# A change to a kernel

A Trainium2 kernel in raw Bass. Each change is traced through the code before it is run; then its result is given, and at the end why.

## The inputs

The reference program's inputs, by name, type and shape:

~~~text
x: float32 [16, 128, 128]
ctx_1024: float32 [16, 128, 128]
fside_BxS2_0: float32 [16, 128]
itok_BxS2_0_7: int32 [16, 128]
mask_BxS2_bf0: bool [16, 128]
L0_attn_w_qkv: float32 [128, 384]
L0_attn_w_out: float32 [128, 128]
L0_xattn_Wq: float32 [128, 128]
L0_xattn_Wk_b: float32 [8, 128, 128]
L0_xattn_Wv_b: float32 [8, 128, 128]
L0_xattn_Wo: float32 [128, 128]
L0_xattn_bo: float32 [128]
L0_ffn_in_proj_w: float32 [384, 128]
L0_ffn_in_proj_b: float32 [384]
L0_ffn_out_proj_w: float32 [128, 128]
L0_ffn_out_proj_b: float32 [128]
L0_ffn_ln1_g: float32 [128]
L0_ffn_ln1_b: float32 [128]
L0_ffn_ln2_g: float32 [128]
L0_ffn_ln2_b: float32 [128]
L0_ffn_wg: float32 [128, 8]
L0_ffn_w1: float32 [8, 128, 512]
L0_ffn_b1: float32 [8, 512]
L0_ffn_w2: float32 [8, 512, 128]
L0_ffn_b2: float32 [8, 128]
~~~

## The kernel

This version passes the check below. Parts that the changes do not touch are left out, as marked.

~~~python
import numpy as np
import concourse.bass as bass
from concourse import mybir
from contextlib import ExitStack
B, S, D = 16, 128, 128
H, HD = 16, 8
NBUCKET = 8
MH, MHD = 4, 32
E, FF = 8, 512
CAP = B * S // E
EPS = 1e-5
MASKED = float(2 ** 100)
QUADS = 4
T = 2 * B
PERIODS = range(-4, T + 7)
Y0_STATS, Y0_ROWS, Y0_TURN = 20, 21, 22
def live(t):
    return 0 <= t < T
SORT_TILES = 23
SORT_GROUP = 4
SORT_GROUPS = 6
SORT_FROM = 6
def sort_group(p):
    return p - SORT_FROM if 0 <= p - SORT_FROM < SORT_GROUPS else None
def tiles_of(i):
    return range(SORT_GROUP * i, min(SORT_GROUP * (i + 1), SORT_TILES))
def decoder_kernel(nc, x, ctx, fside, fsideT, itokT, pad, padT, w_qkv, w_out, wq, wkv, wo, bo,
                   inw, inb, inb_v, ow, ob, g1, be1, g2, be2, wg, w1t, b1t, w2, b2,
                   c_ident, c_ident_bf, c_heads, c_causal, c_samepos, c_before, c_rank,
                   c_batchof, c_pick_expert, c_sort, ctx_sorted, kv_sorted, mask_rows, out):
    f32, f32r, bf16 = mybir.dt.float32, mybir.dt.float32r, mybir.dt.bfloat16
    ALU, ACT, AX = mybir.AluOpType, mybir.ActivationFunctionType, mybir.AxisListType
    FC = FF // 128
    nloads = [0]
    NPOS = S // B
    st = ExitStack()
    with st:
# ... lines 38 to 42 left out
        w_out_sb = sb("w_out_sb", [128, 2, D])
        wq_sb = sb("wq_sb", [128, D])
        wkv_sb = sb("wkv_sb", [128, NBUCKET, 2 * D])
        bo_rows = sb("bo_rows", [128, D])
        inw_sb = sb("inw_sb", [128, 3 * D])
        inb_col = sb("inb_col", [128, 3])
        inb_rows = sb("inb_rows", [128, D])
        ones32 = sb("ones32", [128, MHD])
        ow_sb = sb("ow_sb", [128, D])
        ob_rows = sb("ob_rows", [128, D])
        ln_rows = sb("ln_rows", [128, 4, D])
        wg_sb = sb("wg_sb", [128, E])
        w1t_sb = sb("w1t_sb", [128, E, FC, D])
        w2_sb = sb("w2_sb", [128, E, FC, D])
        b1t_sb = sb("b1t_sb", [128, FC, E])
        b2_sb = sb("b2_sb", [E, D])
        ident = sb("ident", [128, 128])
        causal = sb("causal", [128, 2, QUADS, 128], bf16)
        ident_bf = sb("ident_bf", [128, 128], bf16)
        samepos = sb("samepos", [128, 128], bf16)
        before = sb("before", [128, 128], bf16)
        ones_bf = sb("ones_bf", [128, 128], bf16)
        rank = sb("rank", [128, B, E])
        batchof = sb("batchof", [128, B])
# ... lines 67 to 75 left out
        tk = sb("tk", [128, B, S])
        tq = sb("tq", [128, B])
        pad_words = sb("pad_words", [128, B, S // 4], mybir.dt.int32)
        padT_words = sb("padT_words", [128, B // 4], mybir.dt.int32)
# ... lines 80 to 91 left out
        xn = sb("xn", [128, D])
        xnT = sb("xnT", [128, S])
        kv_sb = sb("kv_sb", [128, B, 2 * D])
        mexp = sb("mexp", [128, E, D])
# ... lines 96 to 104 left out
        ofT = sb("ofT", [128, S])
# ... lines 106 to 134 left out
        y1 = tk[:, :, :]
        vM = ctx_sb[:, :, :]
        prod = pT[:, :, :, :, :].rearrange("p u j r q -> p u (j r q)")[:, :, 0:E * D]\
            .rearrange("p u (e d) -> p u e d", e=E)
        cblk = p_sb[:, 0, :, :, :].rearrange("p j r k -> p (j r) k")
        pick_expert = sb("pick_expert", [E, E, 128])
        pick_all = sb("pick_all", [E, 128])
# ... lines 142 to 148 left out
        def over_wkv(n, *dims):
            used[0] += n
            part = spare[:, used[0] - n:used[0]]
            return part.rearrange("p (a b) -> p a b", b=dims[0]) if dims else part
        lg, r_a, r_b = (over_wkv(B * E, E) for _ in range(3))
        r_m, r_s = over_wkv(B), over_wkv(B)
        gate = over_wkv(B)
        kept = over_wkv(B * E, E)
        keptT = over_wkv(128)
        crep = over_wkv(D)
        b1w2 = over_wkv(E * D, D)
        keptT_bf = sb("keptT_bf", [128, 128], bf16)
        pick_bf = sb("pick_bf", [128, B, E], bf16)
        ps = st.enter_context(nc.psum_tensor("ps", [128, 8, 512], f32))
        bank = [ps[:, i, :] for i in range(8)]
        quad = [b.rearrange("p (r k) -> p r k", r=QUADS) for b in bank]
# ... lines 165 to 171 stand in the diff
            masks_out masks_in_0 masks_in_1 masks_in_2 masks_in_3
            stored m_done m_copied cb_done b1w2_ready crep_done
            crep_copied st_step mv_step ve_ready rs_ready y0_ready y0_biased f_xT_done f_xT_copied
            q_done k_done qT_ready k_ready v_done v_ready f_s_low f_s_high f_max_low f_max_high f_mT_done f_mT_copied f_sT
# ... lines 176 to 181 left out
        kvs_stored = [s["kvs_even_stored"], s["kvs_odd_stored"]]
        kv_in = [s[f"kv_in_{i}"] for i in range(B // 2)]
# ... lines 184 to 186 left out
        def bcast(v):
            return v.unsqueeze(2).broadcast_to([128, B, E])
# ... lines 189 to 196 left out
        def _(sp):
            sp.dma_start(x_sb[:, 0:1, :], x[0:1].rearrange("b s d -> s b d")).then_inc(s["x_in"], 16)
            sp.dma_start(w_qkv_sb[:, :], w_qkv).then_inc(s["wqkv_in"], 16)
            sp.dma_start(x_sb[:, 1:4, :], x[1:4].rearrange("b s d -> s b d")).then_inc(s["x_more_in"], 16)
            sp.dma_start(x_sb[:, 4:B, :], x[4:B].rearrange("b s d -> s b d")).then_inc(s["x_rest_in"], 16)
            sp.dma_start(w_out_sb[:, 0, :], w_out).then_inc(s["attn_w_in"], 16)
            sp.dma_start(ctx_sb[:, :, :], ctx.rearrange("b s d -> s b d")).then_inc(s["ctx_in"], 16)
# ... lines 204 to 235 stand in the diff
                for a in range(2):
                    sp.dma_start(mask_rows[a, :, 4 * i:4 * i + 4, :], both_masks[:, a, 4 * i:4 * i + 4, :])\
                      .then_inc(s["masks_out"], 16)
            def masks_by_group(i):
                sp.wait_ge(s["masks_out"], 32 * i + 32)
                if i == 3:
                    for g in range(QUADS):
                        sp.wait_ge(sT_done[g], B + 4)
                for a in range(2):
                    rows = mask_rows[a, :, 4 * i:4 * i + 4, :].rearrange("(c r) b k -> r c (b k)", r=32)
                    for g in range(QUADS):
                        sp.dma_start(masks[i][group(g), a].rearrange("r c b k -> r c (b k)"), rows)\
                          .then_inc(masks_in[i], 16)
# ... lines 249 to 254 stand in the diff
            sp.dma_start(srt[:, SORT_GROUP:SORT_TILES, :], rows[:, SORT_GROUP:]).then_inc(s["sorted_rest_in"], 16)
            for i in range(SORT_GROUPS):
                n = len(tiles_of(i))
                sp.wait_ge(s["kvs_copied"], 2 * i + 2)
                rows = kv_sorted[512 * i:512 * i + 128 * n].rearrange("(t p) n -> p t n", p=128)
# ... lines 260 to 277 stand in the diff
                  .then_inc(s["stored"], 16)
            sp.wait_ge(s["stored"], 16 * (B // 2))
        @block.vector
        def _(dve):
            dve.memset(zeros, 0.0).then_inc(s["zeros_ready"], 1)
            dve.memset(minus_half[:, :], -0.5).then_inc(s["ones_ready"], 1)
            dve.memset(half16[:, :], -0.5).then_inc(s["ones_ready"], 1)
            dve.memset(ones32[:, :], 1.0).then_inc(s["ones_ready"], 1)
            dve.memset(ones_bf[:, :], 1.0).then_inc(s["ones_ready"], 1)
            dve.memset(m_pad[:, :], 0.0).then_inc(s["ones_ready"], 1)
            dve.memset(vaug, 0.0).then_inc(s["ones_ready"], 1)
            pairs = vaug.rearrange("p u h c -> p (u h c)").rearrange("p (m c) -> p m c", c=64)
            dve.wait_ge(s["ones_ready"], 6)
            dve.memset(pairs[:, :, 8:9], 1.0).then_inc(s["ones_ready"], 1)
            dve.memset(pairs[:, :, 56:57], 1.0).then_inc(s["ones_ready"], 1)
            def negative_pick():
                dve.wait_ge(s["consts_in"], 48)
                dve.tensor_copy(negsel[:, :, :], heads[:, 1, :].unsqueeze(2).broadcast_to([128, QUADS, S]))\
                   .then_inc(s["ones_ready"], 1)
            def scale_wq():
                dve.wait_ge(s["wqkv_in"], 16)
                dve.tensor_scalar(w_qkv_sb[:, 0:D], w_qkv_sb[:, 0:D], HD ** -0.5, None, ALU.mult)\
                   .then_inc(s["wq_ready"], 1)
            def norm_stats(t):
# ... lines 302 to 307 left out
                if t >= B:
                    dve.wait_ge(s["resid_done"], t - B + 1)
                dve.bn_stats(stats[:, :], x_sb[:, t % B, :]).then_inc(s["bn_step"], 1)
            def norm_aggregate(t):
                dve.wait_ge(s["bn_step"], 2 * t + 1)
                if t >= 1:
                    dve.wait_ge(s["xn_ready"], t)
                dve.bn_aggr(mv[:, :], stats[:, :]).then_inc(s["bn_step"], 1)
            def norm_variance(t):
                dve.wait_ge(s["bn_step"], 2 * t + 2)
                if t >= 1:
                    dve.wait_ge(s["pow_done"], t)
                dve.tensor_scalar(veps[:, :], mv[:, 1:2], EPS, None, ALU.add).then_inc(s["veps_ready"], 1)
            def norm_rows(t):
                dve.wait_ge(s["pow_done"], t + 1)
                if t >= 1:
                    dve.wait_ge(s["xT_done"], t)
                dve.tensor_scalar(xn[:, :], x_sb[:, t % B, :], mv[:, 0:1], rstd[:, :],
                                  ALU.subtract, ALU.mult).then_inc(s["xn_ready"], 1)
            def spread(dst, rows):
                return dve.tensor_tensor(dst, rows.unsqueeze(1).broadcast_to([128, QUADS, S]),
# ... lines 329 to 361 left out
                                  rden[:, :].unsqueeze(2).broadcast_to([128, H, HD]),
                                  ALU.mult).then_inc(s["o_ready"], 1)
            def residual(t):
                if t >= B:
# ... lines 366 to 372 stand in the diff
                dve.wait_ge(s["sort_step"], 1)
                dve.tensor_tensor(hotT, itok_f.unsqueeze(2).broadcast_to([128, B, NBUCKET]),
                                  bucket_no.unsqueeze(1).broadcast_to([128, B, NBUCKET]), ALU.is_equal)\
                   .then_inc(s["counting"], 1)
                dve.wait_ge(s["counting"], 1)
                dve.tensor_reduce(over[:, :, 0], hotT.rearrange("p b e -> p e b"), AX.X, ALU.add)\
# ... lines 379 to 381 left out
            def bucket_slots():
                done = [2]
                def settle(ins):
                    done[0] += 1
                    ins.then_inc(s["sort_step"], 1)
                    dve.wait_ge(s["sort_step"], done[0])
# ... lines 388 to 390 left out
                settle(dve.tensor_reduce(ntiles, over, AX.X, ALU.add))
                settle(dve.tensor_tensor(earlier, ntiles.unsqueeze(1).broadcast_to([128, NBUCKET, NBUCKET]),
                                         before_e, ALU.mult))
                settle(dve.tensor_reduce(first, earlier, AX.X, ALU.add))
                settle(dve.tensor_tensor(beyond, first, ntiles, ALU.add))
                settle(dve.tensor_scalar(first, first, 128.0, None, ALU.mult))
                settle(dve.tensor_tensor(spot, counted[:, 0:128].rearrange("p (b e) -> p b e", e=NBUCKET),
                                         first.unsqueeze(1).broadcast_to([128, B, NBUCKET]), ALU.add))
                settle(dve.tensor_tensor(spot, spot, hotT, ALU.mult))
                settle(dve.tensor_reduce(slot_f, spot, AX.X, ALU.add))
# ... lines 401 to 403 left out
                settle(dve.tensor_reduce(bucket_f, passed, AX.X, ALU.add))
                dve.tensor_scalar(tile_bucket[:, :], bucket_f, float(NBUCKET - 1), None, ALU.min)\
                   .then_inc(s["buckets_ready"], 1)
            def pad_masks():
                dve.wait_ge(s["times_in"], 64)
                dve.tensor_scalar(negpad, pad_words[:, :, :].bitcast(mybir.dt.uint8), MASKED, -MASKED,
                                  ALU.mult, ALU.add).then_inc(s["negpad_ready"], 1)
                dve.tensor_scalar(negpadT[:, :], padT_words[:, :].bitcast(mybir.dt.uint8), MASKED, -MASKED,
                                  ALU.mult, ALU.add).then_inc(s["negpad_ready"], 1)
                dve.wait_ge(s["negpad_ready"], 2)
            def cross_masks(b):
                dve.scalar_tensor_tensor(xmask[:, b, :], tk[:, b, :], tq[:, b:b + 1], negpad[:, b, :],
                                         ALU.is_le, ALU.mult).then_inc(s["xmask_ready"], 1)
                dve.tensor_scalar(xmaskT[:, b, :], tk[:, b, :], tq[:, b:b + 1], negpadT[:, b:b + 1],
                                  ALU.is_ge, ALU.mult).then_inc(s["xmaskT_ready"], 1)
            def y0_stats(b):
                dve.wait_ge(s["resid_done"], B + b + 1)
                dve.bn_stats(st16[:, b, :], x_sb[:, b, :]).then_inc(s["st_step"], 1)
            def y0_variance(b):
# ... lines 423 to 425 left out
                dve.tensor_scalar(ve16[:, b:b + 1], mv16[:, b:b + 1, 1], EPS, None, ALU.add)\
# ... lines 427 to 431 left out
            for p in PERIODS:
# ... lines 433 to 438 left out
                if live(p + 1):
                    maxima(p + 1)
                if live(p + 2) and p != -1:
                    keys_by_head(p + 2)
                if live(p + 4) and p != -1:
                    norm_stats(p + 4)
                if live(p - 2):
                    divide(p - 2)
                if live(p + 4) and p != -1:
# ... lines 448 to 451 left out
                if live(p - 3):
                    residual(p - 3)
                if p == T:
                    dve.wait_ge(s["ffn_w_in"], 16 * nloads[0])
                    dve.tensor_scalar(inw_sb[:, 0:D], inw_sb[:, 0:D], MHD ** -0.5, None, ALU.mult)\
                        .then_inc(s["w_ffq_ready"], 1)
                    dve.tensor_scalar(inb_col[:, 0:1], inb_col[:, 0:1], MHD ** -0.5, None, ALU.mult)\
                        .then_inc(s["w_ffq_ready"], 1)
                if live(p + 1):
# ... lines 461 to 463 left out
                if live(p + 4) and p != -1:
# ... lines 465 to 473 left out
                if 0 <= p - Y0_ROWS < B:
                    y0_rows(p - Y0_ROWS)
                if p == B - 4:
# ... lines 477 to 486 stand in the diff
                   .then_inc(s["k_ready"], 1)
            def mha_values(i):
                dve.wait_ge(s["v_done"], i + 1)
                dve.tensor_tensor(vM[:, 4 * i:4 * i + 4, :], quad[6 if i == 0 else 2],
                                  inb_rows[:, :].unsqueeze(1).broadcast_to([128, QUADS, D]), ALU.add)\
# ... lines 492 to 522 left out
            def pair_variance(b, k):
# ... lines 524 to 527 left out
                dve.tensor_scalar(ve16[:, b - 1:b + 1], mv16[:, b - 1:b + 1, 1], EPS, None, ALU.add)\
# ... lines 529 to 533 left out
            def z_rows(b, k, bias, dst, done):
                dve.wait_ge(s["rs_ready"], B + k * (B // 2) + b // 2 + 1)
                dve.wait_ge(s["w_ready"], B * k + b + 1)
                dve.scalar_tensor_tensor(dst[:, b, :], z16[:, b, :], rs16[:, b:b + 1], bias, ALU.mult, ALU.add)\
                   .then_inc(s[done], 1)
            for b in range(B + 3):
                if b < B:
                    dve.wait_ge(s["y0_biased"], b + 1)
                    dve.wait_ge(s["f_proj_done"], b + 1)
                    dve.tensor_tensor(z16[:, b, :], y0[:, b, :], bank[b % 3][:, 0:D], ALU.add)\
                        .then_inc(s["z_ready"], 1)
                if b >= 3:
                    z_rows(b - 3, 0, ln_rows[:, 1, :], y1, "y1_ready")
                if b < B:
                    z_stats(b, 0)
                if 2 <= b < B + 2:
                    z_scaled(b - 2, 0, ln_rows[:, 0, :])
# ... lines 551 to 557 left out
            logits = bank[6][:, 0:B * E].rearrange("p (b e) -> p b e", e=E)
# ... lines 559 to 562 left out
            route(dve.tensor_tensor(r_b[:, :, :], r_b[:, :, :], rank[:, :, :], ALU.mult))
# ... lines 564 to 566 left out
            route(dve.tensor_reduce(r_s[:, :], lg[:, :, :], AX.X, ALU.add))
            dve.reciprocal(gate[:, :], r_s[:, :]).then_inc(s["gate_ready"], 1)
            dve.wait_ge(s["place_done"], 1)
            place = bank[7][:, 0:B * E].rearrange("p (b e) -> p b e", e=E)
# ... lines 571 to 574 left out
            for m in range(B + 5):
                if m < B:
# ... lines 577 to 579 left out
                    dve.tensor_tensor(prod[:, m % 2, :, :], ps[:, 2 * (m % 2):2 * (m % 2) + 2, :]
                                      .rearrange("p a (e d) -> p (a e) d", d=D),
                                      y1T[:, m, :].unsqueeze(1).broadcast_to([128, E, D]), ALU.mult)\
                                          .then_inc(s["gated"], 1)
                b = m - 2
                if 0 <= b < B:
                    dve.wait_ge(s["ffn_done"], b + 1)
                    dve.scalar_tensor_tensor(z16[:, b, :], bank[4 + b % 4][:, 0:D], gate[:, b:b + 1], y1[:, b, :],
                                             ALU.mult, ALU.add).then_inc(s["z_ready"], 1)
# ... lines 589 to 592 left out
                if 4 <= m < B + 4:
                    z_scaled(m - 4, 1, ln_rows[:, 2, :])
# ... lines 595 to 597 left out
        def _(pool):
            pool.wait_ge(s["ones_ready"], 2)
            def norm_power(t):
                pool.wait_ge(s["veps_ready"], t + 1)
                if t >= 1:
                    pool.wait_ge(s["xn_ready"], t)
                pool.tensor_tensor(rstd[:, :], veps[:, :], minus_half[:, :], ALU.pow)\
                    .then_inc(s["pow_done"], 1)
            def scatter_ctx(b):
# ... lines 607 to 610 left out
                pool.indirect_dma_start(ctx_sorted[:, :], bass.IndirectOffsetOnAxis(slot_i[:, b:b + 1], 0),
                                        ctx_sb[:, b, :], None).then_inc(s["scattered"], 16)
            def gather_kv(b):
                if b == 0:
                    for done in kvs_stored:
                        pool.wait_ge(done, 8 * SORT_GROUPS)
                pool.indirect_dma_start(kv_sb[:, b, :], None, kv_sorted[:, :],
                                        bass.IndirectOffsetOnAxis(slot_i[:, b:b + 1], 0)).then_inc(kv_in[b // 2], 16)
            def v_place(t):
                pool.wait_ge(kv_in[(t - B) // 2], 32)
                pool.wait_ge(s["pv_done"], t - 2)
                pool.tensor_copy(v_slots(t), kv_sb[:, t - B, D:2 * D].rearrange("p (m w d) -> p m w d", w=2, d=HD))\
                    .then_inc(s["v_placed"], 1)
            def add_bo(t):
                if t == B:
                    pool.wait_ge(s["xw_in"], 48)
                pool.wait_ge(s["xn_ready"], t + 1)
                rows = x_sb[:, t % B, :]
                pool.tensor_tensor(rows, rows, bo_rows[:, :], ALU.add).then_inc(s["bo_added"], 1)
# ... lines 630 to 633 left out
            for p in PERIODS:
                if live(p + 4):
# ... lines 636 to 641 left out
                if SORT_FROM + SORT_GROUPS <= p < SORT_FROM + SORT_GROUPS + 8:
                    for b in range(2):
                        gather_kv(2 * (p - SORT_FROM - SORT_GROUPS) + b)
                if B <= p + 1 < T:
                    v_place(p + 1)
                if B <= p + 4 < T:
                    add_bo(p + 4)
                b = p - Y0_TURN - 1
                if 0 <= b < B:
                    if b == 0:
                        pool.wait_ge(s["ffn_w_in"], 16 * nloads[0])
                    pool.wait_ge(s["f_xT_done"], b + 1)
                    pool.tensor_tensor(x_sb[:, b, :], x_sb[:, b, :], ln_rows[:, 3, :], ALU.add)\
                        .then_inc(s["xb_ready"], 1)
                    pool.tensor_tensor(y0[:, b, :], y0[:, b, :], ob_rows[:, :], ALU.add).then_inc(s["y0_biased"], 1)
# ... lines 657 to 664 left out
            pool.tensor_tensor(cblk, crep[:, :].unsqueeze(1).broadcast_to([128, B, D]),
                               batchof[:, :].unsqueeze(2).broadcast_to([128, B, D]), ALU.mult)\
                                   .then_inc(s["cblk_ready"], 1)
            powers(1)
        @block.scalar
# ... lines 670 to 680 stand in the diff
                    for g in range(QUADS):
                        act.wait_ge(sT_done[g], t)
                act.copy(mT[:, :], bank[0][:, 0:128]).then_inc(s["mT_copied"], 1)
            def turn_heads(t):
# ... lines 685 to 687 left out
                act.copy(ofT[:, :], bank[2][:, 0:128]).then_inc(s["fT_copied"], 1)
            def exp_group(t, g):
                act.wait_ge(sT_done[g], t + 1)
                if g == 0 and t >= 2:
                    act.wait_ge(s["pv_done"], t - 1)
                act.activation(pT[:, t % 2, g, :, :], quad[4 + g], ACT.Exp).then_inc(s["exped"], 1)
            def copy_heads(t):
                act.wait_ge(s["pv_done"], t + 1)
                if t >= 2:
                    act.wait_ge(s["oTT_done"], t - 1)
# ... lines 698 to 703 stand in the diff
                act.copy(qk_sb[:, t % 4, :, :], bank[5][:, 0:2 * S].rearrange("p (a k) -> p a k", a=2))\
                   .then_inc(s["qk_copied"], 1)
            def place_v(t):
                if t == 0:
                    act.wait_ge(s["ones_ready"], 8)
                if t >= 4:
                    act.wait_ge(s["pv_done"], t - 3)
                act.copy(v_slots(t), bank[5][:, 2 * S:3 * S].rearrange("p (m w d) -> p m w d", w=2, d=HD))\
                   .then_inc(s["v_copied"], 1)
            def copy_counts():
                act.wait_ge(s["counts_done"], 1)
                act.copy(counted, bank[7][:, 0:136]).then_inc(s["counts_copied"], 1)
            def copy_sorted(i):
# ... lines 717 to 720 left out
                act.copy(srtT[:, 0:n, :], quad[4][:, 0:n, :]).then_inc(s["srtT_copied"], 1)
            def kvs_copy(i):
                if i >= 2:
                    act.wait_ge(kvs_stored[i % 2], 16 * (i // 2))
                act.wait_ge(s["kvs_done"], 2 * i + 1)
                act.copy(kv_stage[:, i % 2, 0:2, :], bank[6].rearrange("p (t n) -> p t n", t=2))\
# ... lines 727 to 729 left out
                act.copy(kv_stage[:, i % 2, 2:2 + n, :], bank[7].rearrange("p (t n) -> p t n", t=2)[:, 0:n])\
                   .then_inc(s["kvs_copied"], 1)
            def expert_copy(i):
                act.wait_ge(s["m_done"], i + 1)
                act.copy(mexp[:, 2 * i:2 * i + 2, :], quad[7][:, 0:2, :]).then_inc(s["m_copied"], 1)
            def y0T_copy(b):
                act.wait_ge(s["f_xT_done"], b + 1)
                act.copy(y0T.rearrange("p g (b j) -> p g b j", j=NPOS)[:, :, b, :],
                         bank[4][:, 0:128].rearrange("p (g j) -> p g j", j=NPOS)).then_inc(s["f_xT_copied"], 1)
            act.preload_act_table_set("natural_log_exp_and_others")
            act.dma_start(ident[:, :], c_ident).then_inc(s["ident_in"], 16)
            act.dma_start(itokT_i[:, :], itokT).then_inc(s["sort_in"], 16)
            act.dma_start(sort_c[:, :], c_sort).then_inc(s["sort_in"], 16)
            act.dma_start(before[:, :], c_before).then_inc(s["sort_in"], 16)
            act.dma_start(heads[:, :, :], c_heads).then_inc(s["consts_in"], 16)
            act.dma_start(causal[:, :, :, :], c_causal).then_inc(s["consts_in"], 16)
            act.dma_start(ident_bf[:, :], c_ident_bf).then_inc(s["consts_in"], 16)
# ... lines 747 to 759 stand in the diff
                    copy_sorted(sort_group(p))
                if live(p):
                    exp_group(p, 2)
                    exp_group(p, 3)
                if live(p + 3) and p != -1:
# ... lines 765 to 767 left out
                if p == -2:
                    copy_counts()
                    turn_xn(2)
# ... lines 771 to 774 left out
                if T - 3 <= p < T + 1:
                    expert_copy(p - (T - 3))
                if 0 <= p - Y0_TURN < B:
                    y0T_copy(p - Y0_TURN)
            act.wait_ge(s["ffn_w_in"], 16 * nloads[0])
            act.wait_ge(s["w_ffq_ready"], 2)
            def mha_queries(i):
                act.wait_ge(s["q_done"], i + 1)
                act.activation(qT[:, 4 * i:4 * i + 4, :], quad[4 if i == 0 else 0], ACT.Identity, bias=inb_col[:, 0:1])\
                   .then_inc(s["qT_ready"], 1)
            def mha_turned_max(i):
# ... lines 786 to 788 left out
                act.copy(mT[:, :], bank[3][:, 0:128]).then_inc(s["f_mT_copied"], 1)
# ... lines 790 to 812 left out
            for b in range(B):
                act.wait_ge(s["y1T_done"], b + 1)
                act.copy(y1T[:, b, :], bank[4 + b % 2][:, 0:128]).then_inc(s["y1T_copied"], 1)
                if b in (1, 9):
                    half = b // 9
                    act.wait_ge(s["cb_done"], half + 1)
                    act.copy(b1w2[0:E, 4 * half:4 * half + 4, :], quad[7 - 4 * half][0:E])\
                        .then_inc(s["b1w2_ready"], 1)
                if b == 12:
                    act.wait_ge(s["crep_done"], 1)
                    act.copy(crep[:, :], bank[7][:, 0:128]).then_inc(s["crep_copied"], 1)
# ... lines 824 to 826 left out
            act.copy(keptT_bf[:, :], bank[4][:, 0:128]).then_inc(s["keptT_copied"], 1)
            act.copy(keptT[:, :], bank[4][:, 0:128]).then_inc(s["keptT_copied"], 1)
        @block.tensor
        def _(pe):
            pe.wait_ge(s["ident_in"], 16)
# ... lines 832 to 837 stand in the diff
                if t >= 3:
# ... lines 839 to 845 stand in the diff
                if t >= 1:
                    pe.wait_ge(s["o_ready"], t)
                for i in range(2):
                    mm = pe.transpose(bank[3][:, S * i:S * (i + 1)], oT[:, t % 2, S * i:S * (i + 1)], ident[:, :])
                mm.then_inc(s["oTT_done"], 1)
# ... lines 851 to 857 stand in the diff
                    for g in range(QUADS):
                        pe.matmul(quad[first + g][32 * c:32 * c + 32], ident_bf[group(g), group(g)],
                                  causal[group(g), side, c, :].unsqueeze(1).broadcast_to([32, QUADS, S]),
                                  start=True, stop=False, skip_group_check=True)
# ... lines 862 to 866 left out
                                  start=True, stop=False, skip_group_check=True)
            def scores_by_key(t):
                pe.wait_ge(s["qTm_ready"], t + 1)
                if t >= 1:
# ... lines 871 to 876 stand in the diff
                    pe.wait_ge(s["counts_copied"], 1)
                if sort_group(t - 1) is not None:
                    pe.wait_ge(s["kvs_copied"], 2 * sort_group(t - 1) + 2)
                if t > T - 3:
                    pe.wait_ge(s["m_copied"], t - (T - 3))
# ... lines 882 to 890 left out
            def less_max(t):
                pe.wait_ge(s["mT_copied"], t + 1)
                if t == 0:
                    pe.wait_ge(s["ones_ready"], 9)
# ... lines 895 to 900 left out
            def scores_by_query(t):
                pe.wait_ge(s["kTm_ready"], t + 1)
                if t == 0:
                    pe.wait_ge(s["consts_in"], 48)
                if t >= B:
# ... lines 906 to 920 stand in the diff
                    cross_tiles(0, 0, t - B)
                for g in range(QUADS):
                    pe.matmul(quad[g], qk_sb[group(g), t % 4, 0, :], kTm[group(g), t % 2, :, :],
                              start=False, stop=True, skip_group_check=True)\
                      .then_inc(s["s_low" if g < 2 else "s_high"], 1)
            def weighted_sum(t):
                pe.wait_ge(s["max_low"], min(t + 3, T))
                pe.wait_ge(s["exped"], 4 * t + 4)
# ... lines 929 to 932 left out
                if t >= 1:
                    pe.wait_ge(s["oT_copied"], t)
# ... lines 935 to 941 left out
                mm.then_inc(s["pv_done"], 1)
            def project_qkv(t):
                pe.wait_ge(s["xnT_copied"], t + 1)
                if t >= 3:
                    pe.wait_ge(s["exped"], 4 * (t - 3) + 2)
                elif t >= 1:
                    pe.wait_ge(s["qk_copied"], t)
                    pe.wait_ge(s["v_copied"], t)
                if t % B == 0:
                    pe.wait_ge(s["wq_ready"], t // B + 1)
                if t < B:
                    for a in range(2):
                        pe.matmul(quad[5][:, a, :], w_qkv_sb[:, a * D:(a + 1) * D], xnT[:, :], start=True, stop=True)
                    mm = pe.matmul(quad[5][:, 2, :], xnT[:, :], w_qkv_sb[:, 2 * D:3 * D], start=True, stop=True)
                else:
                    pe.matmul(quad[5][:, 0, :], wq_sb[:, :], xnT[:, :], start=True, stop=True)
                    pe.wait_ge(kv_in[(t - B) // 2], 32)
                    mm = pe.transpose(quad[5][:, 1, :], kv_sb[:, t - B, 0:D], ident[:, :])
                mm.then_inc(s["qkv_done"], 1)
            def project_out(t):
                pe.wait_ge(s["fT_copied"], t + 1)
                if t == 0:
# ... lines 964 to 970 stand in the diff
                pe.wait_ge(s["sort_in"], 48)
                pe.wait_ge(s["ones_ready"], 4)
                hots = hotT.rearrange("p b e -> p (b e)")
                pe.matmul(bank[7][:, 0:128], before[:, :], hots, start=True, stop=False, skip_group_check=True)
# ... lines 975 to 979 left out
            def turn_sorted(i):
# ... lines 981 to 984 left out
                pe.wait_ge(s["exped"], 4 * (i + SORT_FROM) + 1)
                for a, t in enumerate(tiles_of(i)):
                    mm = pe.transpose(quad[4][:, a, :], srt[:, t, :], ident[:, :])
                mm.then_inc(s["srtT_done"], 1)
            def sorted_kv(i, p):
# ... lines 990 to 992 left out
                for a, t in enumerate(tiles):
                    if a % 2 == 0:
                        pe.wait_ge(s["exped"], 4 * p + 3 + a // 2)
                    mm = pe.matmul(bank[6 + a // 2][:, (a % 2) * 2 * D:(a % 2 + 1) * 2 * D], srtT[:, a, :],
                                   wkv_sb[:, t % 8, :], start=True, stop=True)
                    if a % 2 or t == SORT_TILES - 1:
                        mm.then_inc(s["kvs_done"], 1)
# ... lines 1000 to 1005 stand in the diff
                for e in range(2 * i, 2 * i + 2):
                    for c in range(FC):
                        mm = pe.matmul(quad[7][:, e % 2, :], w1t_sb[:, e, c, :], w2_sb[:, e, c, :],
                                       start=(c == 0), stop=(c == FC - 1))
                mm.then_inc(s["m_done"], 1)
            def y0T_turn(b, p):
                pe.wait_ge(s["y0_ready"], b + 1)
                pe.wait_ge(s["exped"], min(4 * p + 1, 4 * T))
                if b >= 1:
                    pe.wait_ge(s["f_xT_copied"], b)
                pe.transpose(bank[4][:, 0:128], y0[:, b, :], ident[:, :]).then_inc(s["f_xT_done"], 1)
            for p in PERIODS:
                if live(p):
                    scores_by_key(p)
                    less_max(p)
                if live(p + 3) and p != -1:
                    turn_xn(p + 3)
                if live(p - 1):
                    weighted_sum(p - 1)
                if live(p - 2):
                    turn_o(p - 2)
                if live(p - 3):
                    turn_heads(p - 3)
                if live(p + 1):
# ... lines 1030 to 1039 stand in the diff
                if sort_group(p) is not None:
                    sorted_kv(sort_group(p), p)
                if T - 3 <= p < T + 1:
                    experts(p - (T - 3), p)
                if 0 <= p - Y0_TURN < B:
                    y0T_turn(p - Y0_TURN, p)
                if live(p + 2):
                    scores_by_query(p + 2)
                if p == -2:
                    project_qkv(2)
            pe.wait_ge(s["f_xT_copied"], B)
            pe.wait_ge(s["m_copied"], 4)
            pe.wait_ge(s["w_ffq_ready"], 2)
            pe.wait_ge(s["oT_copied"], T)
            pe.wait_ge(s["resid_done"], T)
            pe.wait_ge(s["o_ready"], T)
            pe.wait_ge(s["mT_copied"], T)
            pe.wait_ge(s["exped"], 4 * T)
            def mha_project(i, a):
                if i >= 1:
                    pe.wait_ge(s["f_max_low"], i)
                pe.matmul(bank[(4 if i == 0 else 0) + a], inw_sb[:, a * D:(a + 1) * D], y0T[:, 4 * i:4 * i + 4, :],
                          start=True, stop=True).then_inc(s["k_done" if a else "q_done"], 1)
            def mha_project_v(i):
                for r in range(QUADS):
                    mm = pe.matmul(quad[6 if i == 0 else 2][:, r, :], y0T[:, 4 * i + r, :], inw_sb[:, 2 * D:3 * D],
                                   start=True, stop=True)
                mm.then_inc(s["v_done"], 1)
            def same_position(first):
                for c in range(QUADS):
                    for g in range(QUADS):
                        pe.matmul(quad[first + g][32 * c:32 * c + 32], ident_bf[group(g), group(g)],
                                  samepos[group(g), :].unsqueeze(1).broadcast_to([32, QUADS, S]),
# ... lines 1073 to 1094 left out
            def mha_turn_max(i):
                pe.wait_ge(s["f_max_low"], i + 1)
                pe.wait_ge(s["f_max_high"], i + 1)
                pe.transpose(bank[3][:, 0:128], m_pad[:, :], ident[:, :]).then_inc(s["f_mT_done"], 1)
# ... lines 1099 to 1137 left out
            for m in range(B + 6):
                if m < B:
                    if m >= 3:
                        pe.wait_ge(s["z_ready"], m - 2)
                    pe.matmul(bank[m % 3][:, 0:D], aT[:, m, :], ow_sb[:, :], start=True, stop=True)\
                      .then_inc(s["f_proj_done"], 1)
                if m % 2 == 0 and m < 4 * FC:
                    half, c = divmod(m // 2, FC)
                    mm = pe.matmul(quad[7 - 4 * half][0:E], b1t_sb[:, c, :], w2_sb[:, 4 * half:4 * half + 4, c, :],
# ... lines 1147 to 1149 left out
                if m == 16:
                    pe.wait_ge(s["b1w2_ready"], 2)
                    for e in range(E):
                        pe.matmul(bank[7][:, 0:128], pick_expert[:, e, :], b1w2[0:E, e, :],
                                  start=(e == 0), stop=False)
                    pe.matmul(bank[7][:, 0:128], pick_all[:, :], b2_sb[:, :], start=False, stop=True)\
                      .then_inc(s["crep_done"], 1)
                b = m - 5
                if 0 <= b < B:
# ... lines 1159 to 1161 left out
                    pe.transpose(bank[4 + b % 2][:, 0:128], y1[:, b, :], ident[:, :]).then_inc(s["y1T_done"], 1)
                b = m - 6
                if b >= 0:
                    pe.wait_ge(s["y1T_copied"], b + 1)
                    pe.matmul(bank[6][:, b * E:(b + 1) * E], y1T[:, b, :], wg_sb[:, :], start=True, stop=True)\
# ... lines 1167 to 1170 left out
            pe.matmul(bank[7][:, 0:B * E], before[:, :], picks, start=True, stop=False, skip_group_check=True)
            for k in range(1, B):
                mm = pe.matmul(bank[7][:, k * E:B * E], ones_bf[:, :], picks[:, 0:(B - k) * E],
# ... lines 1174 to 1176 left out
            pe.transpose(bank[4][:, 0:128], kept[:, :, :].rearrange("p b e -> p (b e)"), ident[:, :])\
# ... lines 1178 to 1180 left out
            for m in range(B + 1):
                if m < B:
                    if m >= 2:
                        pe.wait_ge(s["gated"], m - 1)
                    for e in range(E):
                        row = m * E + e
# ... lines 1187 to 1191 left out
                if b >= 0:
# ... lines 1193 to 1195 left out
                    for e in range(E):
# ... lines 1197 to 1200 left out
def kernel(**inputs):
# ... lines 1202 to 1209 left out
    arrays = {
        "x": a["x"],
        "ctx": a["ctx_1024"],
        "fside": a["fside_BxS2_0"],
        "fsideT": a["fside_BxS2_0"].T,
        "itokT": a["itok_BxS2_0_7"].T,
        "pad": a["mask_BxS2_bf0"].view(_np.int32),
        "padT": _np.ascontiguousarray(a["mask_BxS2_bf0"].T).view(_np.int32),
        "w_qkv": a["L0_attn_w_qkv"],
        "w_out": a["L0_attn_w_out"],
        "wq": a["L0_xattn_Wq"],
        "wkv": _np.concatenate([a["L0_xattn_Wk_b"], a["L0_xattn_Wv_b"]], axis=2),
        "wo": a["L0_xattn_Wo"],
        "bo": a["L0_xattn_bo"],
        "inw": a["L0_ffn_in_proj_w"].T,
        "inb": a["L0_ffn_in_proj_b"].reshape(3, D).T,
        "inb_v": a["L0_ffn_in_proj_b"].reshape(3, D)[2],
        "ow": a["L0_ffn_out_proj_w"].T,
        "ob": a["L0_ffn_out_proj_b"],
        "g1": a["L0_ffn_ln1_g"],
        "be1": a["L0_ffn_ln1_b"],
        "g2": a["L0_ffn_ln2_g"],
        "be2": a["L0_ffn_ln2_b"],
        "wg": a["L0_ffn_wg"],
        "w1t": a["L0_ffn_w1"].transpose(0, 2, 1),
        "b1t": a["L0_ffn_b1"].T,
        "w2": a["L0_ffn_w2"],
        "b2": a["L0_ffn_b2"],
# ... lines 1238 to 1243 left out
        "c_samepos": _np.where(p[:, None] % 8 == p[None, :] % 8, 0.0, -MASKED).astype(bf),
        "c_before": (p[:, None] < p[None, :]).astype(bf),
        "c_rank": _np.broadcast_to(_np.arange(E, 0, -1, dtype=_np.float32), (128, B, E)),
        "c_batchof": (p[:, None] // E == _np.arange(B)[None, :]).astype(_np.float32),
# ... lines 1248 to 1251 left out
    rows = _np.eye(E)[:, None, None, :] * _np.eye(E)[:, :, None, None]
    rows = _np.concatenate([rows, rows.sum(axis=1, keepdims=True)], axis=1)
    arrays["c_pick_expert"] = _np.broadcast_to(rows, (E, E + 1, B, E)).reshape(E, E + 1, 128).astype(_np.float32)
# ... lines 1255 to 1260 left out
    kv_sorted = nc.dram_tensor("kv_sorted", (SORT_TILES * S, 2 * D), _mybir.dt.float32, kind="Internal").ap()
    mask_rows = nc.dram_tensor("mask_rows", (2, S, B, S), _mybir.dt.bfloat16, kind="Internal").ap()
# ... lines 1263 to 1265 left out
~~~

## The check

Each version is built for the chip and then run in the instruction-level simulator with its race detector on. The run must end, and the outputs must be finite and agree with the reference within bounds. A version can fail by a data race, a semaphore race, a deadlock, NaN or inf, wrong values, a read of memory that it has not written, or a refusal by the build. The simulator fills memory that was never written with NaN and refuses most reads of bytes that still belong to an earlier tile.

## Change 1, to the kernel above

~~~diff
--- before.py
+++ after.py
@@ -165,7 +165,7 @@
         names = """ident_in consts_in sort_in zeros_ready zero_rows sort_step counting counts_done counts_copied slots_ready
             buckets_ready scattered sorted_in sorted_rest_in wkv_even wkv_odd srtT_done srtT_copied kvs_done kvs_copied kvs_even_stored
             kvs_odd_stored kv_in_0 kv_in_1 kv_in_2 kv_in_3 kv_in_4 kv_in_5 kv_in_6 kv_in_7 times_in x_in x_more_in x_rest_in wqkv_in attn_w_in ctx_in xw_in
-            ffn_w_in ones_ready wq_ready w_ffq_ready bn_step veps_ready pow_done xn_ready xT_done xnT_copied
+            ffn_w_in experts_in ones_ready wq_ready w_ffq_ready bn_step veps_ready pow_done xn_ready xT_done xnT_copied
             qkv_done qk_copied v_copied v_placed kTm_ready qTm_ready s_low s_high max_low max_high mT_done
             mT_copied sT_0 sT_1 sT_2 sT_3 exped pv_done oT_copied oTT_done den_done o_ready fT_done
             fT_copied proj_done resid_done bo_added negpad_ready xmask_ready xmaskT_ready
@@ -204,32 +204,37 @@
             sp.wait_ge(s["zeros_ready"], 1)
             sp.dma_start(ctx_sorted.rearrange("(t p) d -> p t d", p=128),
                          zeros.unsqueeze(1).broadcast_to([128, SORT_TILES, D])).then_inc(s["zero_rows"], 16)
-            sp.dma_start(tk[:, :, :], fside.partition_broadcast(128)).then_inc(s["times_in"], 16)
-            sp.dma_start(tq[:, :], fsideT).then_inc(s["times_in"], 16)
-            sp.dma_start(pad_words[:, :, :], pad.partition_broadcast(128)).then_inc(s["times_in"], 16)
-            sp.dma_start(padT_words[:, :], padT).then_inc(s["times_in"], 16)
-            sp.dma_start(wq_sb[:, :], wq).then_inc(s["xw_in"], 16)
-            sp.dma_start(w_out_sb[:, 1, :], wo).then_inc(s["xw_in"], 16)
-            sp.dma_start(bo_rows[:, :], bo.partition_broadcast(128)).then_inc(s["xw_in"], 16)
-            loads = [(w1t_sb[:, :, :, :], w1t.rearrange("e (c p) d -> p e c d", p=128)),
-                     (w2_sb[:, :, :, :], w2.rearrange("e (c p) d -> p e c d", p=128)),
-                     (b1t_sb[:, :, :], b1t.rearrange("(c p) e -> p c e", p=128)), (b2_sb[:, :], b2),
-                     (inw_sb[:, :], inw), (inb_col[:, :], inb),
-                     (inb_rows[:, :], inb_v.partition_broadcast(128)), (ow_sb[:, :], ow),
-                     (ob_rows[:, :], ob.partition_broadcast(128)),
-                     (wg_sb[:, :], wg), (samepos[:, :], c_samepos),
-                     (rank[:, :, :], c_rank), (batchof[:, :], c_batchof),
-                     (pick_all[:, :], c_pick_expert[:, E, :])]
-            loads += [(ln_rows[:, i, :], v.partition_broadcast(128)) for i, v in enumerate((g1, be1, g2, be2))]
-            for dst, src in loads:
-                sp.dma_start(dst, src).then_inc(s["ffn_w_in"], 16)
-            sp.dma_start(pick_expert[:, :, :], c_pick_expert[:, 0:E, :]).then_inc(s["ffn_w_in"], 16)
-            nloads[0] = len(loads) + 1
             def bucket_weights(i):
                 for t in tiles_of(i):
                     e = sp.value_load(tile_bucket[0:1, t:t + 1], min_val=0, max_val=NBUCKET - 1)
                     sp.dma_start(wkv_sb[:, t % 8, :], wkv[bass.ds(e, 1), :, :].rearrange("o d n -> d (o n)"))\
                       .then_inc(wkv_in[i % 2], 16)
+            def times_and_pads():
+                sp.dma_start(tk[:, :, :], fside.partition_broadcast(128)).then_inc(s["times_in"], 16)
+                sp.dma_start(tq[:, :], fsideT).then_inc(s["times_in"], 16)
+                sp.dma_start(pad_words[:, :, :], pad.partition_broadcast(128)).then_inc(s["times_in"], 16)
+                sp.dma_start(padT_words[:, :], padT).then_inc(s["times_in"], 16)
+            def cross_weights():
+                sp.dma_start(wq_sb[:, :], wq).then_inc(s["xw_in"], 16)
+                sp.dma_start(w_out_sb[:, 1, :], wo).then_inc(s["xw_in"], 16)
+                sp.dma_start(bo_rows[:, :], bo.partition_broadcast(128)).then_inc(s["xw_in"], 16)
+            def expert_weights(e):
+                sp.wait_ge(s["pv_done"], 15 + e)
+                sp.dma_start(w1t_sb[:, e, :, :], w1t[e].rearrange("(c p) d -> p c d", p=128))\
+                  .then_inc(s["experts_in"], 16)
+                sp.dma_start(w2_sb[:, e, :, :], w2[e].rearrange("(c p) d -> p c d", p=128))\
+                  .then_inc(s["experts_in"], 16)
+            small = [(inw_sb[:, :], inw), (inb_col[:, :], inb), (inb_rows[:, :], inb_v.partition_broadcast(128)),
+                     (ow_sb[:, :], ow), (ob_rows[:, :], ob.partition_broadcast(128))]
+            small += [(ln_rows[:, i, :], v.partition_broadcast(128)) for i, v in enumerate((g1, be1, g2, be2))]
+            small += [(b1t_sb[:, :, :], b1t.rearrange("(c p) e -> p c e", p=128)), (b2_sb[:, :], b2),
+                      (wg_sb[:, :], wg), (samepos[:, :], c_samepos), (rank[:, :, :], c_rank),
+                      (batchof[:, :], c_batchof), (pick_all[:, :], c_pick_expert[:, E, :]),
+                      (pick_expert[:, :, :], c_pick_expert[:, 0:E, :])]
+            nloads[0] = len(small)
+            def small_weights(part):
+                for dst, src in small[6 * part:6 * part + 6]:
+                    sp.dma_start(dst, src).then_inc(s["ffn_w_in"], 16)
             def masks_to_rows(i):
                 sp.wait_ge(s["xmask_ready"], 4 * i + 4)
                 sp.wait_ge(s["xmaskT_ready"], 4 * i + 4)
@@ -249,6 +254,8 @@
             sp.wait_ge(s["buckets_ready"], 1)
             bucket_weights(0)
             bucket_weights(1)
+            sp.wait_ge(s["scattered"], 16 * 10)
+            times_and_pads()
             sp.wait_ge(s["scattered"], 16 * B)
             rows = ctx_sorted.rearrange("(t p) d -> p t d", p=128)
             sp.dma_start(srt[:, 0:SORT_GROUP, :], rows[:, 0:SORT_GROUP]).then_inc(s["sorted_in"], 16)
@@ -260,18 +267,29 @@
                 sp.dma_start(rows, kv_stage[:, i % 2, 0:n, :]).then_inc(kvs_stored[i % 2], 16)
                 if i + 2 < SORT_GROUPS:
                     bucket_weights(i + 2)
-                if i == 1:
+                if i == 0:
+                    cross_weights()
+                if i == 2:
                     masks_to_rows(0)
-                if i == 2:
+                if i == 3:
                     masks_by_group(0)
             masks_to_rows(1)
-            for done in kvs_stored:
-                sp.wait_ge(done, 8 * SORT_GROUPS)
+            sp.wait_ge(kv_in[0], 32)
             masks_by_group(1)
+            expert_weights(0)
+            expert_weights(1)
             masks_to_rows(2)
+            small_weights(0)
             masks_by_group(2)
+            expert_weights(2)
+            small_weights(1)
+            expert_weights(3)
+            small_weights(2)
+            expert_weights(4)
             masks_to_rows(3)
             masks_by_group(3)
+            for e in range(5, E):
+                expert_weights(e)
             for i in range(B // 2):
                 sp.wait_ge(s["out_rows"], 2 * i + 2)
                 sp.dma_start(out[2 * i:2 * i + 2].rearrange("b s d -> s b d"), y0[:, 2 * i:2 * i + 2, :])\
@@ -366,7 +384,7 @@
                     dve.wait_ge(s["bo_added"], t - B + 1)
                 dve.wait_ge(s["proj_done"], t + 1)
                 rows = x_sb[:, t % B, :]
-                dve.tensor_tensor(rows, rows, bank[2][:, 128:256], ALU.add).then_inc(s["resid_done"], 1)
+                dve.tensor_tensor(rows, rows, bank[5][:, 384:512], ALU.add).then_inc(s["resid_done"], 1)
             def bucket_hots():
                 dve.wait_ge(s["sort_in"], 48)
                 dve.tensor_copy(itok_f, itokT_i[:, :]).then_inc(s["sort_step"], 1)
@@ -477,10 +495,10 @@
                     dve.wait_ge(s["xw_in"], 48)
                     dve.tensor_scalar(wq_sb[:, :], wq_sb[:, :], HD ** -0.5, None, ALU.mult)\
                        .then_inc(s["wq_ready"], 1)
-                if p == 3:
+                if p == 4:
                     pad_masks()
-                if 0 <= p - 3 < B:
-                    cross_masks(p - 3)
+                if 0 <= p - 4 < B:
+                    cross_masks(p - 4)
             def mha_keys(i):
                 dve.wait_ge(s["k_done"], i + 1)
                 dve.tensor_scalar(kT[:, 4 * i:4 * i + 4, :], quad[5 if i == 0 else 1], inb_col[:, 1:2], None, ALU.add)\
@@ -670,11 +688,9 @@
         def _(act):
             def turn_xn(t):
                 act.wait_ge(s["xT_done"], t + 1)
-                if t >= 4:
-                    act.wait_ge(s["pv_done"], t - 3)
                 if t >= 1:
                     act.wait_ge(s["qkv_done"], t)
-                act.copy(xnT[:, :], bank[6 if t == 2 else 1][:, 256:384]).then_inc(s["xnT_copied"], 1)
+                act.copy(xnT[:, :], bank[6 if t == 2 else 0][:, 128:256]).then_inc(s["xnT_copied"], 1)
             def turn_max(t):
                 act.wait_ge(s["mT_done"], t + 1)
                 if t >= 1:
@@ -698,6 +714,8 @@
                 act.copy(oT[:, t % 2, :], bank[1][:, 0:2 * S]).then_inc(s["oT_copied"], 1)
             def copy_qk(t):
                 act.wait_ge(s["qkv_done"], t + 1)
+                if t >= 6:
+                    act.wait_ge(s["resid_done"], t - 5)
                 if t >= 4:
                     act.wait_ge(s["qTm_ready"], t - 3)
                     act.wait_ge(s["kTm_ready"], t - 3)
@@ -747,13 +765,14 @@
             for p in PERIODS:
                 if live(p):
                     exp_group(p, 0)
+                if live(p + 3) and p != -1:
+                    turn_xn(p + 3)
+                if live(p):
                     exp_group(p, 1)
                 if live(p - 1):
                     copy_heads(p - 1)
                 if live(p - 3):
                     turn_heads(p - 3)
-                if live(p + 3) and p != -1:
-                    turn_xn(p + 3)
                 if live(p + 1):
                     turn_max(p + 1)
                 if sort_group(p) is not None:
@@ -832,6 +851,7 @@
             def turn_max(t):
                 pe.wait_ge(s["max_low"], t + 1)
                 pe.wait_ge(s["max_high"], t + 1)
+                pe.wait_ge(s["xnT_copied"], min(t + 3, T))
                 pe.transpose(bank[0][:, 0:128], m_pad[:, :], ident[:, :]).then_inc(s["mT_done"], 1)
             def turn_xn(t):
                 pe.wait_ge(s["xn_ready"], t + 1)
@@ -839,7 +859,7 @@
                     pe.wait_ge(s["max_low"], t - 1)
                 elif t == 1:
                     pe.wait_ge(s["xnT_copied"], t)
-                pe.transpose(bank[6 if t == 2 else 1][:, 256:384], xn[:, :], ident[:, :]).then_inc(s["xT_done"], 1)
+                pe.transpose(bank[6 if t == 2 else 0][:, 128:256], xn[:, :], ident[:, :]).then_inc(s["xT_done"], 1)
             def turn_o(t):
                 pe.wait_ge(s["oT_copied"], t + 1)
                 pe.wait_ge(s["max_high"], min(t + 4, T))
@@ -851,7 +871,7 @@
             def turn_heads(t):
                 pe.wait_ge(s["o_ready"], t + 1)
                 if t >= 1:
-                    pe.wait_ge(s["resid_done"], t)
+                    pe.wait_ge(s["fT_copied"], t)
                 pe.transpose(bank[2][:, 0:128], o_sb[:, t % 2, :], ident[:, :]).then_inc(s["fT_done"], 1)
             def causal_tiles(first, side):
                 for c in range(QUADS):
@@ -871,6 +891,8 @@
                     pe.wait_ge(s["exped"], 4 * t)
                 if sort_group(t - 1) is not None:
                     pe.wait_ge(s["srtT_copied"], sort_group(t - 1) + 1)
+                if t >= 4:
+                    pe.wait_ge(s["resid_done"], t - 3)
                 pe.wait_ge(s["qk_copied"], min(t + 3, T))
                 pe.wait_ge(s["v_copied"], min(t + 3, B))
                 if t == 0:
@@ -906,15 +928,14 @@
                     pe.wait_ge(masks_in[(t - B) // 4], 128)
                 for g in (0, 1, 3, 2):
                     if g == 0 and t >= 1:
+                        pe.wait_ge(s["xnT_copied"], min(t + 2, T))
                         pe.wait_ge(s["mT_copied"], t)
-                    if g == 1:
-                        pe.wait_ge(s["xnT_copied"], min(t + 2, T))
-                        if t >= 3:
-                            pe.wait_ge(s["oT_copied"], t - 2)
+                    if g == 1 and t >= 3:
+                        pe.wait_ge(s["oT_copied"], t - 2)
                     if g == 3 and t >= 4:
                         pe.wait_ge(s["o_ready"], t - 3)
                     if g == 2 and t >= 5:
-                        pe.wait_ge(s["resid_done"], t - 4)
+                        pe.wait_ge(s["fT_copied"], t - 4)
                 if t < B:
                     causal_tiles(0, 0)
                 else:
@@ -964,7 +985,10 @@
                     pe.wait_ge(s["attn_w_in"], 16)
                 if t == B:
                     pe.wait_ge(s["xw_in"], 48)
-                pe.matmul(bank[2][:, 128:256], ofT[:, :], w_out_sb[:, t // B, :], start=True, stop=True)\
+                pe.wait_ge(s["exped"], min(4 * t + 14, 4 * T))
+                if t >= 1:
+                    pe.wait_ge(s["resid_done"], t)
+                pe.matmul(bank[5][:, 384:512], ofT[:, :], w_out_sb[:, t // B, :], start=True, stop=True)\
                   .then_inc(s["proj_done"], 1)
             def count_buckets():
                 pe.wait_ge(s["counting"], 2)
@@ -1000,6 +1024,7 @@
             def experts(i, p):
                 if i == 0:
                     pe.wait_ge(s["ffn_w_in"], 16 * nloads[0])
+                    pe.wait_ge(s["experts_in"], 32 * E)
                 else:
                     pe.wait_ge(s["m_copied"], i)
                 pe.wait_ge(s["exped"], min(4 * p + 4, 4 * T))
@@ -1030,10 +1055,10 @@
                     turn_max(p + 1)
                 if sort_group(p) is not None:
                     turn_sorted(sort_group(p))
+                if live(p + 3) and p != -1:
+                    project_qkv(p + 3)
                 if live(p - 3):
                     project_out(p - 3)
-                if live(p + 3) and p != -1:
-                    project_qkv(p + 3)
                 if p == -2:
                     count_buckets()
                     turn_xn(2)
~~~

### Trace

**Step 1. Hunks in order.**
- Names: adds semaphore `experts_in`.
- SP loads: the time and pad loads, `xw_in` loads and FFN loads become functions. `w1t_sb`/`w2_sb` load per expert behind `pv_done`, counted on `experts_in`; 17 small loads stay on `ffn_w_in`.
- SP: new `sp.wait_ge(s["scattered"], 16 * 10)` before `times_and_pads()`.
- SP loop and tail: `cross_weights` at i=0, mask transfers later, `kvs_stored` waits replaced by `kv_in[0]`, and expert and small loads interleaved.
- DVE: `residual` reads `bank[5][:, 384:512]`; masks start at p=4.
- ACT: `turn_xn` reads bank 0 128:256, loses its `pv_done` wait and moves after `exp_group(p, 0)`; `copy_qk` gains a `resid_done` wait.
- PE: xT goes to bank 0, the projection to bank 5, waits follow, and `project_qkv` precedes `project_out`.

**Step 2. Load counts.** `small` has 5+4+8 = 17 entries. Parts 0, 1, 2 take 6, 6, 5. `nloads[0]` = 17, so the consumers' wait is 272, the full total. `experts_in` gets 8·2·16 = 256 = `32 * E`, also full. `w1t[e]` is [FF, D], and the split gives [128, 4, 128], matching `w1t_sb[:, e, :, :]`.

**Step 3. Bank 0: can xT meet the mT transpose or the scores?** At p=5 PE runs `less_max(5)`, which waits `mT_copied` 6, so the old mT has been read. `turn_xn(8)` waits `max_low` 7, so `maxima(6)` has finished reading bank 0. `turn_max(6)` waits `xnT_copied` 9, which is the copy of xn 8. `scores_by_query(7)` waits `xnT_copied` 9 and `mT_copied` 7. At the start, t=0 skips that branch, but `project_qkv(1)` precedes `scores_by_query(0)` and waits `xnT_copied` 2. xn 2 uses bank 6. At the end `min(..., T)` caps the counts. Bank 0 is serialized; the removed `pv_done` wait concerned bank 1, which `turn_xn` no longer reads.

**Step 4. Bank 5: do DVE and ACT, or DVE and PE, collide?** At p=5: `project_qkv(8)` waits `exped` 22, then `project_out(2)` waits `exped` 4·2+14 = 22 and `resid_done` 2. `copy_qk(8)` waits `resid_done` 3, so ACT reads only after `residual(2)`. `place_v` follows on the same queue. `scores_by_key(6)` waits `resid_done` 3, so the next PE write and the next exponent read come after DVE. `project_qkv(9)` is behind that wait. At p=3, `copy_qk(6)` waits 1, the first projection. After p=T-1 only projections use the bank, each behind the preceding residual; the tail waits `resid_done` T. Each projection is a single start/stop matmul, and the score groups have closed by then, so clearing the bits harms nothing.

**Step 5. Bank 2.** `turn_heads(t)` waits `fT_copied` t, and `scores_by_query(t)` waits `fT_copied` t-4, the transpose issued in that same period. The residual no longer reads there, so these waits replace `resid_done`.

**Step 6. Does the new order make a cycle?** ACT `turn_xn(p+3)` needs PE's `turn_xn`, which precedes everything that needs `exp_group(p, 1)`, plus `qkv_done` from the period before. `copy_qk(p+3)` needs `residual(p-3)`, which needs `project_out(p-3)`, which needs `exped` 4p+2 and ACT's `turn_heads(p-3)`; both precede `copy_qk` on ACT. DVE's printed predecessors of the residual use earlier results. No cycle appears.

**Step 7. SP tail.** `masks_by_group(1)` waits `kv_in[0]` 32. Pool waits both `kvs_stored` totals before that gather, so the old order holds through Pool. Each `masks_out` wait comes before the next `masks_to_rows`, so 32, 64, 96, 128 are full values. Expert 0 waits `pv_done` 15 (p=15); masks 2 are needed for t=24 at p=22. Expert 4 waits 19, and masks 3 then wait `sT_done` 20, ahead of t=28. Experts 5 to 7 end at p=22, before PE asks at p=29. `cross_weights` issues at i=0 (p=6), ahead of its p=12 readers. Nothing hangs here.

**Step 8. `scattered` at 160: which increments satisfy it?** `scatter_ctx(b)` ends with `.then_inc(s["scattered"], 16)`, one indirect DMA for each of 16 batches, total 256. The old wait, `16 * B`, is met only by all of them. The new one asks for 160 while the rest may be in flight. The Trainium skill's DMA page says that two DMAs through one queue are not ordered in completion, that 16 engines finish independently, and that, with several DMAs in flight, a shared semaphore's intermediate value does not say which transfer landed. Thus 160 may be ten whole scatters, or partial increments of eleven or more. Different increments can meet it.

Does something space the scatters? Lines 607 to 610 are left out, as is the loop around the call; a wait there for each earlier scatter would make 160 exact. The printed part has none. Printed code elsewhere uses separate semaphores for such cases: `x_in`, `x_more_in`, `x_rest_in`, and `kv_in_0` to `kv_in_7` for gathers from this same queue.

Does data depend on it? `times_and_pads` writes `tk`, `tq` and the pad words, none of which a scatter reads in the printed code, so the wait is pacing and values would survive. The semaphore rule is broken regardless of values.

**Step 9. Progress past that wait.** DVE blocks in `pad_masks` at p=4 until `times_in` 64, after ten scatters. Scatters must precede the p=6 sort, so a hang is unlikely; the scatter schedule is left out.

**Step 10. Weighing.** The bank moves, the expert loads and the mask order close on printed waits. What stays open is the partial wait on a semaphore that sixteen DMAs increment. It is met early, before `srt` is loaded. The forecast is a semaphore race there, with a pass remaining if the hidden lines order the scatters.

Verdict before the run: it fails with a semaphore race (chance of passing: 35 in 100).

### Result

The version failed with a semaphore race.

~~~text
SemaphoreRace: Pool (I-2340) increments semaphore 111:scattered from 160 to 176 and is not ordered after SP (I-174)'s wait for it >= 160, which can be met by Pool (I-2301) (incremented it to 16), Pool (I-2304) (incremented it to 32), Pool (I-2307) (incremented it to 48), Pool (I-2310) (incremented it to 64), Pool (I-2316) (incremented it to 80), Pool (I-2319) (incremented it to 96), Pool (I-2322) (incremented it to 112), Pool (I-2328) (incremented it to 128), Pool (I-2331) (incremented it to 144), Pool (I-2334) (incremented it to 160) and also by Pool (I-2304) (incremented it to 32), Pool (I-2307) (incremented it to 48), Pool (I-2310) (incremented it to 64), Pool (I-2316) (incremented it to 80), Pool (I-2319) (incremented it to 96), Pool (I-2322) (incremented it to 112), Pool (I-2328) (incremented it to 128), Pool (I-2331) (incremented it to 144), Pool (I-2334) (incremented it to 160) an
~~~

## Why change 1 failed

Another version passed the same check. Against the failing version:

~~~diff
--- before.py
+++ after.py
@@ -254,7 +254,7 @@
             sp.wait_ge(s["buckets_ready"], 1)
             bucket_weights(0)
             bucket_weights(1)
-            sp.wait_ge(s["scattered"], 16 * 10)
+            sp.wait_ge(s["pv_done"], 2)
             times_and_pads()
             sp.wait_ge(s["scattered"], 16 * B)
             rows = ctx_sorted.rearrange("(t p) d -> p t d", p=128)
~~~

The added line `sp.wait_ge(s["scattered"], 16 * 10)` asks for 160 on a semaphore that sixteen scatters, one per `scatter_ctx(b)`, each raise by 16 to a total of 256. The message shows that SP's wait (I-174) can be met by the ten increments I-2301 to I-2334, and equally by a set beginning at I-2304. Pool's I-2340, raising the count from 160 to 176, is not ordered after the wait. So nothing holds the later scatters back until SP has passed or until the ten counted scatters have completed, and 160 does not identify which scatters completed. The passing wait `16 * B` is met only by the full total.

The rule stands in the message, and the DMA page supports it: while several DMAs that share a semaphore are in flight, an intermediate value does not tell which bytes have landed.

The repair waits for `pv_done` 2 instead. PE raises that by one per period, at its `mm.then_inc(s["pv_done"], 1)`. The partial wait is gone, which is a cure of the ambiguity. The printed code reads no scatter result in `times_and_pads`: it fills `tk`, `tq`, `pad_words` and `padT_words` from inputs, so the wait serves as pacing. On a chip an early or late passing would likely shift only timing; the harm appears to be the checker's objection alone, not run on hardware.

The trace in hindsight. Step 8 decided it: the partial count of 160 out of 256, tied to the DMA page's rule. Its caveat that left-out lines 607 to 610 might order each scatter is settled by the message: they do not. Step 9's point on progress rested partly on the hidden scatter schedule; the simulator's stop at the race leaves it open for this version, though the repaired one runs to the end with a different wait. The bank, expert-load and mask steps (2 to 7) agree with the repaired version's pass, which keeps those hunks' code.

To carry over. When a new wait asks for less than the full total of a semaphore that several DMAs raise, check that each later increment is ordered after that wait or after the increments that it counts; otherwise the count does not say which transfers finished.
